# A change to a kernel

A Trainium2 kernel in raw Bass. Each change is traced through the code before it is run; then its result is given, and at the end why.

## The inputs

From the reference program:

~~~python
kernel_name = 'mk_prb_d1_jaxref_r8_040e68'
_drawn_inputs = setup_inputs
def setup_inputs(seed: int=0):
    np.random.seed(seed)
    _w = jnp.asarray
    def _L0_attn_setup():
        import jax, jax.numpy as jnp
        import numpy as np
        from jax import lax
        B, L, H = (2, 128, 256)
        E, N, TR, K = (512, 16, 128, 4)
        key = jax.random.key(seed)
        ks = jax.random.split(key, 10)
        s = lambda d: 1.0 / np.sqrt(d)
        return {'input_states': jax.random.normal(ks[0], (B, L, H), jnp.float32), 'W_in': jax.random.normal(ks[1], (H, 2 * E), jnp.float32) * s(H), 'conv_kernel': jax.random.normal(ks[2], (E, 1, K), jnp.float32) * s(K), 'conv_bias': jax.random.normal(ks[3], (E,), jnp.float32) * 0.01, 'W_x': jax.random.normal(ks[4], (E, TR + 2 * N), jnp.float32) * s(E), 'W_dt': jax.random.normal(ks[5], (TR, E), jnp.float32) * s(TR), 'b_dt': jax.random.normal(ks[6], (E,), jnp.float32) * 0.01, 'W_out': jax.random.normal(ks[7], (E, H), jnp.float32) * s(E), 'A_log': jax.random.uniform(ks[8], (E, N), jnp.float32, 0.0, 2.0), 'D': jax.random.normal(ks[9], (E,), jnp.float32)}
    _L0_attn_in = _L0_attn_setup()
    def _L0_ffn_setup():
        import jax, jax.numpy as jnp
        import numpy as np
        B, S, H, E, K, I = (2, 128, 256, 32, 8, 96)
        key = jax.random.key(seed)
        ks = jax.random.split(key, 5)
        scaled = lambda k, shp, fan: jax.random.normal(k, shp, jnp.float32) * fan ** (-0.5)
        return {'hidden_states': jax.random.normal(ks[0], (B, S, H), jnp.float32), 'router_w': scaled(ks[1], (E, H), H), 'w_gate': scaled(ks[2], (E, H, I), H), 'w_up': scaled(ks[3], (E, H, I), H), 'w_down': scaled(ks[4], (E, I, H), I)}
    _L0_ffn_in = _L0_ffn_setup()
    _d = {'L0_attn_input_states': _L0_attn_in['input_states'], 'L0_attn_W_in': _L0_attn_in['W_in'], 'L0_attn_conv_kernel': _L0_attn_in['conv_kernel'], 'L0_attn_conv_bias': _L0_attn_in['conv_bias'], 'L0_attn_W_x': _L0_attn_in['W_x'], 'L0_attn_W_dt': _L0_attn_in['W_dt'], 'L0_attn_b_dt': _L0_attn_in['b_dt'], 'L0_attn_W_out': _L0_attn_in['W_out'], 'L0_attn_A_log': _L0_attn_in['A_log'], 'L0_attn_D': _L0_attn_in['D'], 'L0_ffn_router_w': _L0_ffn_in['router_w'], 'L0_ffn_w_gate': _L0_ffn_in['w_gate'], 'L0_ffn_w_up': _L0_ffn_in['w_up'], 'L0_ffn_w_down': _L0_ffn_in['w_down']}
    _x0 = _d['L0_attn_input_states']
    _d['L0_attn_input_states'] = jax.random.normal(jax.random.fold_in(jax.random.key(seed), 1), (16, 256, 256), dtype=_x0.dtype)
    del _x0
    return _d
def setup_inputs(seed=0):
    import zlib
    import numpy as np
    out = dict(_drawn_inputs(seed))
    spreads = {}
    factors = {'L0_attn_conv_bias': 8.0, 'L0_attn_b_dt': 22.201}
    for name, (base, spread) in spreads.items():
        noise = np.random.default_rng([zlib.crc32(name.encode()), seed]).standard_normal(out[name].shape)
        drawn = base * np.exp(spread * noise) if base else spread * noise
        out[name] = jnp.asarray(drawn.astype(out[name].dtype))
    for name, factor in factors.items():
        out[name] = (out[name] * factor).astype(out[name].dtype)
    return out
~~~

## The kernel

This version passes the check below. Parts that the changes do not touch are left out, as marked.

~~~python
from contextlib import ExitStack
import concourse.bass as bass
from concourse import mybir
F32 = mybir.dt.float32
F32R = mybir.dt.float32r
ALU = mybir.AluOpType
ACT = mybir.ActivationFunctionType
AX_X = mybir.AxisListType.X
P = 128
def build(nc, x_d, w_in_d, conv_k_d, conv_b_d, w_x_d, w_dt_d, b_dt_d, w_out_d, a_log_d, d_d,
          router_d, w_gate_d, w_up_d, w_down_d, out_d):
    BLOCKS, T, H = x_d.shape
    E, NS = a_log_d.shape
# ... lines 14 to 16 left out
    TT, HT, ET = T // P, H // P, E // P
    UT = X * U // P
    PAIRS = UT // 2
    TOPK = 8
    assert (TT, HT, ET, R, NS) == (2, 2, 4, P, 16) and BLOCKS % 2 == 0 and UT == 24
    HALVES = [2, 2, 1, 0, 2, 2, 2, 2, 2, 1, 1, 1, 2, 1, 1, 2]
    AHEAD = 2
    assert HALVES[0] == 2 and len(HALVES) == NS and sum(HALVES) == 2 * PAIRS
    def halves(s):
        return range(sum(HALVES[:s]), sum(HALVES[:s + 1]))
    PAIR_AT = [s for p in range(PAIRS) for s in range(NS) if 2 * p + 1 in halves(s)]
    FRONT = ["xnT", "hid0", "hid1", "logits", "weightsT", "low", "dt0", "dt1", "C"]
    STEP = {"xnT": 1, "hid0": 2, "hid1": 3, "logits": 4, "weightsT": 8, "low": 9, "dt0": 10, "dt1": 11, "C": 12}
    TAP_STEP = (5, 6)
    GATE_STEP = (13, 14)
    BY_SCALAR = [name for name in FRONT if name not in ("xnT", "logits")]
    NF, NA = len(FRONT), len(BY_SCALAR)
# ... lines 34 to 39 stand in the diff
        for t in range(2):
            at = (2 * p + t) * P
            for e in range(at // U, (at + P - 1) // U + 1):
                found.append((t, max(e * U - at, 0), min((e + 1) * U - at, P), e))
        return found
    assert all(len(pieces(p)) == 4 for p in range(PAIRS)) and PAIRS % RING == 0
    with ExitStack() as ctx:
        def sb(name, shape, dtype=F32):
            return ctx.enter_context(nc.sbuf_tensor(name, shape, dtype))
        def pb(name, shape):
            return ctx.enter_context(nc.psum_tensor(name, shape, F32))
        def sem(name):
            return ctx.enter_context(nc.semaphore(name))
        w_gate = [sb(f"w_gate_{x}", [P, HT, UT * P], F32R) for x in ("hi", "lo")]
        w_up = [sb(f"w_up_{x}", [P, HT, UT * P], F32R) for x in ("hi", "lo")]
        w_in = [sb(f"w_in_{x}", [P, HT, 2 * E], F32R) for x in ("hi", "lo")]
        router = [sb(f"router_{x}", [P, HT, X], F32R) for x in ("hi", "lo")]
        w_x = sb("w_x", [P, ET, R + 2 * NS])
        w_dt = sb("w_dt", [P, E])
        w_out = sb("w_out", [P, ET, H])
        ident = sb("ident", [P, P])
        neg_a = sb("neg_a", [P, ET, NS])
# ... lines 62 to 75 left out
        expl = sb("expl", [P, TT, X])
        top = sb("top", [P, TT, TOPK])
        rest = sb("rest", [P, TT, X])
        topsum = sb("topsum", [P, TT])
        inv = sb("inv", [P, TT])
        rw = logit
        low = sb("low", [P, T])
        rwT = low[0:X, :]
        bcT = sb("bcT", [2 * NS, T])
        c_tok = sb("c_tok", [P, 2, TT, 2 * NS])
        PAD = TAPS - 1
        u2p = sb("u2p", [P, 2, ET, PAD + T])
        hp = u2p
        u2 = u2p[:, :, :, PAD:]
        dt = sb("dt", [P, 2, ET, T])
        conv = dt
        du2 = sb("du2", [P, 2, ET, T])
        tmp = du2
        gate2 = sb("gate2", [P, ET, T])
# ... lines 95 to 109 stand in the diff
        b_dram = nc.dram_tensor("b_dram", [2, NS, T], F32).ap()
        w_small_loaded = sem("w_small_loaded")
        w_front_loaded = sem("w_front_loaded")
        w_late_loaded = sem("w_late_loaded")
        staged = [sem(f"staged{k}") for k in range(len(staging))]
# ... lines 115 to 117 left out
        zeroed = sem("zeroed")
# ... lines 119 to 139 left out
        b_stored = sem("b_stored")
# ... lines 141 to 152 left out
        rw_loaded = [sem(f"rw_loaded{m}") for m in range(RING)]
        w_down_loaded = [sem(f"w_down_loaded{m}") for m in range(RING)]
        decay_ready = sem("decay_ready")
        b_ready = sem("b_ready")
# ... lines 157 to 170 stand in the diff
        stored = sem("stored")
        def wait_alone(eng, signal, value):
            if not isinstance(value, int):
                eng.wait_ge(started, 1)
            eng.wait_ge(signal, value)
        splits = [(w_in[0][:, k, :], w_in[1][:, k, :], w_in_d[k * P:(k + 1) * P, :]) for k in range(HT)]
        es, us = X // WGROUPS, X // WGROUPS * U
        for g in range(WGROUPS):
            for dst, src in ((w_gate, w_gate_d), (w_up, w_up_d)):
# ... lines 180 to 185 left out
        def staged_part(k):
            return staging[k % len(staging)][:, 0:splits[k][0].shape[1]]
# ... lines 188 to 192 left out
            for by in split:
                eng.wait_ge(by, count // 2)
        def first_pair(i, p=0):
# ... lines 196 to 201 stand in the diff
            body(0, 0, True, False)
            with eng.Fori(0, (BLOCKS - 2) // 2) as g:
                body(2 * g + 1, 1, False, False)
                body(2 * g + 2, 0, False, False)
            body(BLOCKS - 1, 1, False, True)
        block = ctx.enter_context(nc.Block())
        @block.sync
        def _(sp):
            def tokens(dram, i):
                one = dram[i, :, :] if isinstance(i, int) else dram[bass.ds(i, 1), :, :].rearrange("o t h -> (o t) h")
# ... lines 212 to 214 left out
            def load_rw(q, p):
                for t, lo, hi, e in pieces(p):
                    sp.dma_start(rw_rep[lo:hi, p % RING, t, :], rw_dram[q, e:e + 1, :].broadcast_to([hi - lo, T])).then_inc(rw_loaded[p % RING], 16)
            def load_down(p, tiles=(0, 1)):
                for t in tiles:
                    rows = w_down_d.rearrange("e i h -> (e i) h")[(2 * p + t) * P:(2 * p + t + 1) * P, :]
                    sp.dma_start(w_down[:, p % RING, t, :], rows).then_inc(w_down_loaded[p % RING], 16)
            load_x(0)
            sp.dma_start(router_rows, router_d).then_inc(w_small_loaded, 16)
            sp.dma_start(neg_a[:, :, :], a_log_d.rearrange("(c p) n -> p c n", p=P)).then_inc(w_small_loaded, 16)
# ... lines 225 to 227 left out
            for k, (hi, lo, src) in enumerate(splits):
                m = k % len(staging)
                if k >= len(staging):
                    sp.wait_ge(split[k % 2], (k - len(staging)) // 2 + 1)
# ... lines 232 to 253 left out
            def main(i, q, first, last, ahead):
                for p in range(PAIRS):
                    if p + 2 < PAIRS or not last:
                        if not (first and p == 0):
                            sp.wait_ge(pair_ready, i * PAIRS + p)
# ... lines 259 to 266 left out
                    if (p + 2 < PAIRS or not last) and not (first and p == 0):
                        sp.wait_ge(pair_used, i * PAIRS + p)
# ... lines 269 to 279 left out
            store(BLOCKS - 1)
            sp.wait_ge(stored, BLOCKS * 16)
            sp.wait_ge(rw_stored, BLOCKS * 16)
            sp.wait_ge(b_stored, BLOCKS * 16)
        @block.gpsimd
        def _(pool):
            pool.memset(minus_half[:, :], -0.5).then_inc(started, 1)
            pool.memset(eps[:, :], 1e-5).then_inc(started, 1)
            pool.memset(ident[:, :], 0.0).then_inc(zeroed, 1)
            pool.memset(hp[:, :, :, 0:PAD], 0.0).then_inc(zeroed, 1)
            pool.wait_ge(zeroed, 1)
            pool.affine_select(out=ident[:, :], in_=ident[:, :], compare_op=ALU.not_equal, fill=1.0, base=0,
                               pattern=[[-1, P]], channel_multiplier=1).then_inc(ident_ready, 1)
            def norm(i):
                pool.wait_ge(started, 2)
                pool.wait_ge(moments_ready, i + 1)
                pool.tensor_tensor(var_eps[:, :], moments[:, :, 1], eps[:, :], ALU.add).then_inc(var_ready, 1)
                pool.wait_ge(var_ready, i + 1)
                pool.tensor_tensor(rstd[:, :], var_eps[:, :], minus_half[:, :], ALU.pow).then_inc(rstd_ready, 1)
# ... lines 299 to 312 stand in the diff
                pool.wait_ge(rw_loaded[p % RING], (i * (PAIRS // RING) + p // RING + 1) * 4 * 16)
                pool.wait_ge(pair_mul, i * PAIRS + p + 1)
                pool.tensor_tensor(moe[:, p % RING, :, :], moe[:, p % RING, :, :], rw_rep[:, p % RING, :, :], ALU.mult).then_inc(pair_ready, 1)
            def tap_1(i, q):
# ... lines 317 to 323 stand in the diff
                split_lo(pool, k)
                if k == 3:
# ... lines 326 to 343 stand in the diff
                        weigh(i, PAIR_AT.index(s - 1))
                    elif s == 0 and not first:
                        weigh(i - 1, PAIRS - 1)
                    if not last and s == 4:
                        tap_1(i + 1, 1 - q)
                    if not last and s == 14:
                        step_input(i + 1, 1 - q)
            blocks(pool, main)
            weigh(BLOCKS - 1, PAIRS - 1)
            gated(BLOCKS - 1, 1)
        @block.scalar
        def _(act):
            act.wait_ge(w_small_loaded, 6 * 16)
            act.activation(neg_a[:, :, :], neg_a[:, :, :], ACT.Exp).then_inc(a_exp, 1)
            act.wait_ge(router_turned, 1)
            act.activation(router[0][:, :, :], front_ps[:, 0, 0:HT * X].rearrange("p (k e) -> p k e", k=HT), ACT.Copy).then_inc(router_hi, 1)
# ... lines 360 to 378 stand in the diff
                    act.activation(xnT[0][:, q, :, :], front_ps[:, :, :], ACT.Copy).then_inc(xnT_hi, 1)
                elif name in ("hid0", "hid1"):
                    e = 2 * (name == "hid1")
                    if first_pair(i) and name == "hid0":
                        act.wait_ge(zeroed, 2)
                    act.activation(hp[:, q, e:e + 2, PAD:], front_ps[:, :, :], ACT.Copy).then_inc(front_read_a, 1)
                elif name == "weightsT":
                    act.activation(rwT, front_ps[0:X, 0, :], ACT.Copy).then_inc(front_read_a, 1)
                    act.wait_ge(front_read_a, read_a(i, name))
                    act.dma_start(rw_dram[q, :, :], rwT).then_inc(rw_stored, 16)
                elif name == "low":
                    act.wait_ge(rw_stored, (i + 1) * 16)
                    act.activation(low[:, :], front_ps[:, 0, :], ACT.Copy, scale=0.5)
                    if not first_pair(i):
                        act.wait_ge(b_stored, i * 16)
                    act.activation(bcT[:, :], front_ps[0:2 * NS, 1, :], ACT.Copy, scale=0.5).then_inc(front_read_a, 1)
                    act.wait_ge(front_read_a, read_a(i, name))
                    act.dma_start(b_dram[q, :, :], bcT[0:NS, :]).then_inc(b_stored, 16)
                elif name == "C":
                    act.activation(c_tok[:, q, :, :], front_ps[:, 0, 0:TT * 2 * NS].rearrange("p (t n) -> p t n", t=TT),
                                   ACT.Copy, scale=0.25).then_inc(front_read_a, 1)
                elif name in ("dt0", "dt1"):
                    e = 2 * (name == "dt1")
                    for j in range(2):
                        last = act.activation(conv[:, q, e + j, :], front_ps[:, j, :], ACT.Identity, bias=b_dt[:, e + j:e + j + 1])
                    last.then_inc(front_read_a, 1)
# ... lines 405 to 411 stand in the diff
                act.activation(expl[:, :, :], logit[:, :, :], ACT.Exp).then_inc(expl_ready, 1)
            def conv_first(i, q):
                act.wait_ge(front_read_a, read_a(i, "hid1"))
                for e in range(ET):
                    act.activation(tmp[:, q, e, :], hp[:, q, e, 1:1 + T], ACT.Copy, scale=conv_k[:, e, 1:2])
                for e in range(ET):
                    last = act.activation(conv[:, q, e, :], hp[:, q, e, 0:T], ACT.Identity, bias=conv_b[:, e:e + 1], scale=conv_k[:, e, 0:1])
                last.then_inc(z_ready, 1)
            def conv_silu(i, q):
                act.wait_ge(conv_step, i * 3 + 3)
                act.activation(tmp[:, q, :, :], conv[:, q, :, :], ACT.Tanh, scale=0.5).then_inc(conv_tanh, 1)
            def minus_abs_exp(i, q):
# ... lines 424 to 426 left out
                act.activation(tmp[:, q, :, :], tmp[:, q, :, :], ACT.Exp, scale=-1.0).then_inc(soft_step, 1)
            def softplus(i, q):
                act.wait_ge(soft_step, 3 * i + 2)
# ... lines 430 to 440 stand in the diff
                for name in FRONT:
                    if STEP[name] == s:
# ... lines 443 to 451 left out
            for s in range(NS):
                front_at(s, 0, 0)
                for k in SPLIT_AT[s]:
                    act.wait_ge(staged[k % len(staging)], (k // len(staging) + 1) * 16)
                    act.activation(splits[k][0], staged_part(k), ACT.Copy).then_inc(split_hi, 1)
# ... lines 457 to 472 stand in the diff
                        front_at(s, i + 1, 1 - q)
                    if s in GATE_STEP:
                        gate(i, GATE_STEP.index(s))
                    c = (s - 1) // BCH
                    if s % BCH == 1 and (c + 2 < CHUNKS or not last):
                        if c + 2 == CHUNKS:
                            wait_alone(act, b_stored, (i + 2) * 16)
                        act.wait_ge(b_ready, i * NS + (c + 1) * BCH)
                        load_b(q if c + 2 < CHUNKS else 1 - q, (c + 2) % CHUNKS)
# ... lines 482 to 487 stand in the diff
            dve.wait_ge(a_exp, 1)
            dve.tensor_scalar(neg_a[:, :, :], neg_a[:, :, :], -1.0, None, ALU.mult).then_inc(a_ready, 1)
            dve.tensor_scalar(d_quarter[:, :], d_quarter[:, :], 0.25, None, ALU.mult).then_inc(a_ready, 1)
            def norm(i):
                dve.wait_ge(x_loaded, (i + 1) * 16)
                for c in range(TT):
# ... lines 494 to 496 left out
                for c in range(TT):
                    last = dve.bn_aggr(moments[:, c, :], stats[:, c, :])
                last.then_inc(moments_ready, 1)
            def normed(i):
                dve.wait_ge(rstd_ready, i + 1)
                for c in range(TT):
                    last = dve.tensor_scalar(x_in[:, c, :], x_in[:, c, :], moments[:, c, 0:1], rstd[:, c:c + 1],
                                             ALU.subtract, ALU.mult)
# ... lines 505 to 508 left out
            def logits(i):
                ps = front_ps[:, 0, 0:TT * X].rearrange("p (t e) -> p t e", t=TT)
                dve.wait_ge(front_filled, filled(i, "logits"))
                dve.tensor_reduce(lmax[:, :], ps, AX_X, ALU.max).then_inc(lmax_ready, 1)
                dve.wait_ge(lmax_ready, 2 * i + 1)
                dve.tensor_tensor(logit[:, :, :], ps, lmax[:, :, None].broadcast_to([P, TT, X]), ALU.subtract).then_inc(lmax_ready, 1)
            def route(i):
# ... lines 516 to 522 left out
                dve.tensor_reduce(topsum[:, :], top[:, :, :], AX_X, ALU.add).then_inc(rw_step, 1)
                dve.wait_ge(rw_step, 3 * i + 1)
                dve.reciprocal(inv[:, :], topsum[:, :]).then_inc(rw_step, 1)
                dve.scalar_tensor_tensor(out=rest[:, :, :], in0=rest[:, :, :], scalar=0.0, in1=expl[:, :, :],
                                         op0=ALU.is_lt, op1=ALU.mult).then_inc(rw_step, 1)
                dve.wait_ge(rw_step, 3 * i + 3)
                if not (isinstance(i, int) and i == 0):
                    dve.wait_ge(front_filled, filled(i - 1, "weightsT"))
                dve.scalar_tensor_tensor(out=rw[:, :, :], in0=rest[:, :, :], scalar=0.5,
                                         in1=inv[:, :, None].broadcast_to([P, TT, X]), op0=ALU.mult, op1=ALU.mult).then_inc(rw_ready, 1)
            def gate(i, half):
                dve.wait_ge(gate_tanh, 2 * i + half + 1)
                g = gate2[:, 2 * half:2 * half + 2, :]
                dve.scalar_tensor_tensor(out=g, in0=g, scalar=1.0, in1=front_ps[:, :, :], op0=ALU.add, op1=ALU.mult).then_inc(gate_read, 1)
            def taps(i, q, k):
                dve.wait_ge(conv_step, 3 * i + k - 1)
                for e in range(ET):
                    last = dve.scalar_tensor_tensor(out=conv[:, q, e, :], in0=hp[:, q, e, k:k + T], scalar=conv_k[:, e, k:k + 1],
                                                    in1=conv[:, q, e, :], op0=ALU.mult, op1=ALU.add)
                last.then_inc(conv_step, 1)
            def silu(i, q):
                dve.wait_ge(conv_tanh, i + 1)
                dve.scalar_tensor_tensor(out=u2[:, q, :, :], in0=tmp[:, q, :, :], scalar=1.0, in1=conv[:, q, :, :],
                                         op0=ALU.add, op1=ALU.mult).then_inc(u2_ready, 1)
            def steps(i, q):
# ... lines 548 to 580 stand in the diff
                dve.tensor_tensor(res[:, :, :], res[:, :, :], out_ps[:, :, :], ALU.add).then_inc(res_ready, 1)
            def front_at(s, i, q):
# ... lines 583 to 586 left out
                if s == 5:
                    logits(i)
                if s == 7:
                    route(i)
                if s in TAP_STEP:
                    taps(i, q, 2 + TAP_STEP.index(s))
# ... lines 593 to 600 left out
                    split_lo(dve, k)
            def main(i, q, first, last):
                for s in range(NS):
                    if s - 1 in GATE_STEP:
# ... lines 605 to 619 stand in the diff
                        pair(i - 1, PAIRS - 1)
                    if not last:
                        front_at(s, i + 1, 1 - q)
                    if s == 2 and not first:
                        total(i - 1)
# ... lines 625 to 632 stand in the diff
            pe.wait_ge(ident_ready, 1)
            pe.wait_ge(w_small_loaded, 6 * 16)
            for k in range(HT):
                last = pe.transpose(front_ps[:, 0, k * X:(k + 1) * X], router_rows[:, k * P:(k + 1) * P], ident[0:X, 0:X])
            last.then_inc(router_turned, 1)
            def split_product(out, w, x, start=True, stop=True):
                terms = [(k, a, b) for k in range(HT) for a, b in ((0, 0), (0, 1), (1, 0))]
                for at, (k, a, b) in enumerate(terms):
                    last = pe.matmul(out, w(a, k), x(b, k), start=(at == 0), stop=(at == len(terms) - 1))
                return last
            def front(name, i, q):
                if name == "xnT":
                    if first_pair(i):
                        pe.wait_ge(router_ready, 1)
                    elif not (isinstance(i, int) and i == 1):
                        pe.wait_ge(gate_read, 2 * (i - 1))
                    pe.wait_ge(xn_ready, i + 1)
                    for h in range(HT):
                        for c in range(TT):
# ... lines 652 to 682 left out
                elif name == "C":
                    pe.wait_ge(front_read_a, read_a(i, "dt1"))
                    for c in range(TT):
                        last = pe.matmul(front_ps[:, 0, c * 2 * NS:(c + 1) * 2 * NS], bcT[:, c * P:(c + 1) * P],
                                         ident[0:2 * NS, 0:2 * NS], start=True, stop=True)
                elif name in ("dt0", "dt1"):
# ... lines 689 to 693 left out
            def gate(i, q, half, last):
                if half == 0:
                    if not last:
                        pe.wait_ge(front_read_a, read_a(i + 1, "C"))
# ... lines 698 to 701 left out
                for j in range(2):
                    m = ET + 2 * half + j
# ... lines 704 to 725 stand in the diff
                    group = (2 * p + 1) * WGROUPS // UT
# ... lines 727 to 738 stand in the diff
                if p == 0 and not first_pair(i):
                    pe.wait_ge(res_ready, i)
                for j in range(2):
                    for c in range(TT):
                        last = pe.matmul(out_ps[:, c, :], moe[:, p % RING, j, c * P:(c + 1) * P], w_down[:, p % RING, j, :],
                                         start=(p == 0 and j == 0 and c == 0), stop=False, skip_group_check=True)
                last.then_inc(pair_used, 1)
# ... lines 746 to 757 stand in the diff
                    for which in range(2):
                        pair_in(0, 0, int(name == "C"), which)
# ... lines 760 to 768 stand in the diff
                            pair_in(i, q, p, which)
                        if which == 1 and p >= 2:
# ... lines 771 to 780 stand in the diff
                        if not last and STEP[name] == s:
                            front(name, i + 1, 1 - q)
                    if s in GATE_STEP:
# ... lines 784 to 793 stand in the diff
        'L0_ffn_w_gate', 'L0_ffn_w_up', 'L0_ffn_w_down']
def kernel(**inputs):
# ... lines 796 to 810 left out
~~~

## The check

Each version is built for the chip and then run in the instruction-level simulator with its race detector on. The run must end, and the outputs must be finite and agree with the reference within bounds. A version can fail by a data race, a semaphore race, a deadlock, NaN or inf, wrong values, a read of memory that it has not written, or a refusal by the build. The simulator fills memory that was never written with NaN and refuses most reads of bytes that still belong to an earlier tile. The race detector takes semaphore waits and drains, with what follows from them, as order. Queue order serves between TensorE's matmuls and transposes, except in the row-tile case below; on another engine it does not order a compute instruction's write after an earlier compute instruction's read, whatever the distance. It also counts as data races, when nothing orders them, two engines on one PSUM bank and 32-partition quadrant, reads included; two matmuls from different row tiles of one tiling mode into one bank and quadrant; and two Pool instructions in which different Q7 cores both read or both write the same 16 partitions, the cores being counted from each operand's start partition. A wait on an engine's compute instruction covers its earlier compute instructions. Most reads of SBUF or PSUM bytes last written under another tensor's name are refused, padding included.

## Change 1, to the kernel above

~~~diff
--- before.py
+++ after.py
@@ -34,6 +34,8 @@
     BCH = 2
     CHUNKS = NS // BCH
     RING = 3
+    STATES = 4
+    BANKS = 3
     WGROUPS = 4
     def pieces(p):
         found = []
@@ -95,15 +97,15 @@
         b_rep = sb("b_rep", [P, 2, BCH, T])
         rw_rep = sb("rw_rep", [P, RING, 2, T])
         w_down = sb("w_down", [P, RING, 2, H])
-        decay = sb("decay", [P, 2, ET, T])
-        state = sb("state", [P, 2, ET, T])
+        state = sb("state", [P, STATES, ET, T])
         acc = sb("acc", [P, TT, E])
         moe = sb("moe", [P, RING, 2, T])
         res = sb("res", [P, TT, H])
-        staging = [x[:, m, :, :].rearrange("p e t -> p (e t)") for x in (decay, state) for m in range(2)]
+        staging = [state[:, m, :, :].rearrange("p e t -> p (e t)") for m in range(STATES)]
         router_rows = acc[0:X, 0, 0:H]
-        pair_ps = pb("pair_ps", [P, 2, 2, 2, T])
-        turn_ps = pb("turn_ps", [P, TT, E])
+        pair_ps = pb("pair_ps", [P, BANKS, 2, T])
+        decay = pb("decay", [P, 2, 2, T])
+        turn_ps = pb("turn_ps", [P, E])
         out_ps = pb("out_ps", [P, TT, H])
         front_ps = pb("front_ps", [P, 2, T])
         rw_dram = nc.dram_tensor("rw_dram", [2, X, T], F32).ap()
@@ -157,14 +159,17 @@
         scanned = sem("scanned")
         turned = sem("turned")
         added = sem("added")
-        pair_filled = sem("pair_filled")
+        gate_in = sem("gate_in")
+        up_in = sem("up_in")
         pair_tanh = sem("pair_tanh")
         pair_mul = sem("pair_mul")
         pair_ready = sem("pair_ready")
         pair_used = sem("pair_used")
         y_turned = sem("y_turned")
-        y_step = sem("y_step")
+        gate_done = sem("gate_done")
+        y_summed = sem("y_summed")
         y_ready = sem("y_ready")
+        decay_zeroed = sem("decay_zeroed")
         out_filled = sem("out_filled")
         res_loaded = sem("res_loaded")
         res_ready = sem("res_ready")
@@ -196,6 +201,10 @@
             return isinstance(i, int) and i == 0 and p == 0
         def filled(i, name):
             return i * NF + FRONT.index(name) + 1
+        def bank(p, which):
+            return pair_ps[:, (2 * p + which) % BANKS, :, :]
+        def half_at(i, n, h):
+            return (i * NS + n) * 2 + h + 1
         def read_a(i, name):
             return i * NA + BY_SCALAR.index(name) + 1
         def blocks(eng, body):
@@ -299,14 +308,15 @@
             def step_input(i, q):
                 pool.wait_ge(dt_ready, i + 1)
                 pool.tensor_tensor(du2[:, q, :, :], u2[:, q, :, :], dt[:, q, :, :], ALU.mult).then_inc(du_ready, 1)
-            def state_input(i, q, n, m):
+            def state_input(i, q, n):
+                m = n % STATES
                 if n == 0:
                     pool.wait_ge(du_ready, i + 1)
                 if n % BCH == 0:
                     c = n // BCH
                     pool.wait_ge(b_loaded[c % 2], (i * (CHUNKS // 2) + c // 2 + 1) * 16)
-                if not (isinstance(i, int) and i == 0 and n < 2):
-                    pool.wait_ge(turned, i * NS + n - 1)
+                if not (isinstance(i, int) and i == 0 and n < STATES):
+                    pool.wait_ge(turned, half_at(i, n - STATES, 1))
                 pool.tensor_tensor(state[:, m, :, :], du2[:, q, :, :],
                                    b_rep[:, n // BCH % 2, n % BCH, :][:, None, :].broadcast_to([P, ET, T]), ALU.mult).then_inc(b_ready, 1)
             def weigh(i, p):
@@ -317,7 +327,7 @@
                 pool.wait_ge(z_ready, i + 1)
                 pool.tensor_tensor(conv[:, q, :, :], conv[:, q, :, :], tmp[:, q, :, :], ALU.add).then_inc(conv_step, 1)
             def gated(i, q):
-                pool.wait_ge(y_ready, 2 * i + 1)
+                pool.wait_ge(y_summed, 2 * i + 2)
                 pool.tensor_tensor(u2[:, q, :, :], u2[:, q, :, :], gate2[:, :, :], ALU.mult).then_inc(y_ready, 1)
             norm(0)
             for k in range(1, len(splits), 2):
@@ -326,18 +336,18 @@
                     tap_1(0, 0)
             step_input(0, 0)
             wait_split(pool, len(splits))
-            pool.memset(decay[:, :, :, 0:1], 0.0).then_inc(zeroed, 1)
-            state_input(0, 0, 0, 0)
+            state_input(0, 0, 0)
+            state_input(0, 0, 1)
             def main(i, q, first, last):
                 for s in range(NS):
                     if s == 1:
                         weigh(i, 0)
                         if not first:
                             gated(i - 1, 1 - q)
-                    if s < NS - 1:
-                        state_input(i, q, s + 1, (s + 1) % 2)
+                    if s < NS - 2:
+                        state_input(i, q, s + 2)
                     elif not last:
-                        state_input(i + 1, 1 - q, 0, 0)
+                        state_input(i + 1, 1 - q, s + 2 - NS)
                     if not last and s == 0:
                         norm(i + 1)
                     if s > 1 and s - 1 in PAIR_AT:
@@ -360,19 +370,20 @@
             def load_b(q, c):
                 src = b_dram[q, c * BCH:(c + 1) * BCH, :]
                 act.dma_start(b_rep[:, c % 2, :, :], src[None, :, :].broadcast_to([P, BCH, T])).then_inc(b_loaded[c % 2], 16)
-            def decays(i, q, n, m):
-                if n == 0:
+            def decays(i, q, n, h):
+                if n == 0 and h == 0:
                     act.wait_ge(dt_ready, i + 1)
-                if not (isinstance(i, int) and i == 0 and n < 2):
-                    act.wait_ge(scanned, i * NS + n - 1)
-                for e in range(ET):
-                    last = act.activation(decay[:, m, e, 1:T], dt[:, q, e, 1:T], ACT.Exp, scale=neg_a[:, e, n:n + 1])
+                if not (isinstance(i, int) and i == 0 and n == 0):
+                    act.wait_ge(scanned, half_at(i, n - 1, h))
+                for j in range(2):
+                    e = 2 * h + j
+                    last = act.activation(decay[:, h, j, 1:T], dt[:, q, e, 1:T], ACT.Exp, scale=neg_a[:, e, n:n + 1])
                 last.then_inc(decay_ready, 1)
             def pair(i, p):
-                act.wait_ge(pair_filled, i * PAIRS + p + 1)
+                act.wait_ge(gate_in, i * PAIRS + p + 1)
                 if not (isinstance(i, int) and i == 0 and p < RING):
                     act.wait_ge(pair_used, i * PAIRS + p - RING + 1)
-                act.activation(moe[:, p % RING, :, :], pair_ps[:, p % 2, 0, :, :], ACT.Tanh, scale=0.5).then_inc(pair_tanh, 1)
+                act.activation(moe[:, p % RING, :, :], bank(p, 0), ACT.Tanh, scale=0.5).then_inc(pair_tanh, 1)
             def front(name, i, q):
                 act.wait_ge(front_filled, filled(i, name))
                 if name == "xnT":
@@ -405,7 +416,7 @@
             def gate(i, half):
                 act.wait_ge(gate_filled, 2 * i + half + 1)
                 if half == 0 and not first_pair(i):
-                    act.wait_ge(y_ready, 2 * i)
+                    act.wait_ge(y_ready, i)
                 act.activation(gate2[:, 2 * half:2 * half + 2, :], front_ps[:, :, :], ACT.Tanh, scale=0.5).then_inc(gate_tanh, 1)
             def router_exp(i):
                 act.wait_ge(lmax_ready, i * 2 + 2)
@@ -430,11 +441,10 @@
                 act.activation(tmp[:, q, :, :], tmp[:, q, :, :], ACT.Ln, bias=1.0).then_inc(soft_step, 1)
             def first_state(i, q):
                 if not (isinstance(i, int) and i == 0):
-                    act.wait_ge(y_turned, i)
+                    act.wait_ge(y_turned, 2 * i)
                 for c in range(TT):
-                    act.wait_ge(turned, i * NS + 1)
-                    last = act.activation(acc[:, c, :], turn_ps[:, c, :], ACT.Copy, scale=c_tok[:, q, c, NS:NS + 1])
-                last.then_inc(added, 1)
+                    act.wait_ge(turned, half_at(i, 0, c))
+                    act.activation(acc[:, c, :], turn_ps[:, :], ACT.Copy, scale=c_tok[:, q, c, NS:NS + 1]).then_inc(added, 1)
             def front_at(s, i, q):
                 if s == 12:
                     softplus(i, q)
@@ -457,16 +467,17 @@
             act.wait_ge(b_stored, 16)
             for c in range(2):
                 load_b(0, c)
-            act.wait_ge(zeroed, 3)
-            decays(0, 0, 0, 0)
+            for h in range(2):
+                decays(0, 0, 0, h)
             def main(i, q, first, last):
                 for s in range(NS):
-                    if s < NS - 1:
-                        decays(i, q, s + 1, (s + 1) % 2)
-                    elif not last:
-                        decays(i + 1, 1 - q, 0, 0)
-                    if s in PAIR_AT:
-                        pair(i, PAIR_AT.index(s))
+                    for h in range(2):
+                        if s < NS - 1:
+                            decays(i, q, s + 1, h)
+                        elif not last:
+                            decays(i + 1, 1 - q, 0, h)
+                        if h == 0 and s in PAIR_AT:
+                            pair(i, PAIR_AT.index(s))
                     if s == 1:
                         first_state(i, q)
                     if not last:
@@ -482,6 +493,7 @@
             blocks(act, main)
         @block.vector
         def _(dve):
+            dve.memset(decay[:, :, :, 0:1], 0.0).then_inc(decay_zeroed, 1)
             dve.wait_ge(router_hi, 1)
             dve.tensor_tensor(router[1][:, :, :], front_ps[:, 0, 0:HT * X].rearrange("p (k e) -> p k e", k=HT),
                               router[0][:, :, :].bitcast(F32), ALU.subtract).then_inc(router_ready, 1)
@@ -548,33 +560,36 @@
                 dve.wait_ge(soft_step, 3 * i + 3)
                 dve.scalar_tensor_tensor(out=dt[:, q, :, :], in0=conv[:, q, :, :], scalar=0.0, in1=tmp[:, q, :, :],
                                          op0=ALU.max, op1=ALU.add).then_inc(dt_ready, 1)
-            def scan(i, n, m):
-                dve.wait_ge(decay_ready, i * NS + n + 1)
-                dve.wait_ge(b_ready, i * NS + n + 1)
-                h = state[:, m, :, :].rearrange("p e t -> p (e t)")
-                dve.tensor_tensor_scan(h, decay[:, m, :, :].rearrange("p e t -> p (e t)"), h, 0.0,
+            def scan(i, n, h):
+                if first_pair(i) and n == 0 and h == 0:
+                    dve.wait_ge(decay_zeroed, 1)
+                dve.wait_ge(decay_ready, half_at(i, n, h))
+                if h == 0:
+                    dve.wait_ge(b_ready, i * NS + n + 1)
+                x = state[:, n % STATES, 2 * h:2 * h + 2, :].rearrange("p e t -> p (e t)")
+                dve.tensor_tensor_scan(x, decay[:, h, :, :].rearrange("p e t -> p (e t)"), x, 0.0,
                                        ALU.mult, ALU.add).then_inc(scanned, 1)
-            def add_state(i, q, n):
-                for c in range(TT):
-                    dve.wait_ge(turned, i * NS + n + 1)
-                    scale = c_tok[:, q, c, NS + n:NS + n + 1]
-                    dve.wait_ge(added, i * NS + n)
-                    last = dve.scalar_tensor_tensor(out=acc[:, c, :], in0=turn_ps[:, c, :], scalar=scale,
-                                                    in1=acc[:, c, :], op0=ALU.mult, op1=ALU.add)
-                last.then_inc(added, 1)
+            def add_state(i, q, n, c):
+                dve.wait_ge(turned, half_at(i, n, c))
+                scale = c_tok[:, q, c, NS + n:NS + n + 1]
+                dve.wait_ge(added, half_at(i, n - 1, c))
+                dve.scalar_tensor_tensor(out=acc[:, c, :], in0=turn_ps[:, :], scalar=scale,
+                                         in1=acc[:, c, :], op0=ALU.mult, op1=ALU.add).then_inc(added, 1)
             def pair(i, p):
                 dve.wait_ge(pair_tanh, i * PAIRS + p + 1)
                 m = moe[:, p % RING, :, :]
-                dve.scalar_tensor_tensor(out=m, in0=m, scalar=1.0, in1=pair_ps[:, p % 2, 0, :, :],
-                                         op0=ALU.add, op1=ALU.mult).then_inc(y_step, 1)
-                dve.wait_ge(y_step, i * PAIRS + p + 1)
-                dve.tensor_tensor(m, m, pair_ps[:, p % 2, 1, :, :], ALU.mult).then_inc(pair_mul, 1)
-            def gated_sum(i, q):
-                dve.wait_ge(y_turned, i + 1)
-                for e in range(ET):
+                dve.scalar_tensor_tensor(out=m, in0=m, scalar=1.0, in1=bank(p, 0),
+                                         op0=ALU.add, op1=ALU.mult).then_inc(gate_done, 1)
+                dve.wait_ge(up_in, i * PAIRS + p + 1)
+                dve.wait_ge(gate_done, i * PAIRS + p + 1)
+                dve.tensor_tensor(m, m, bank(p, 1), ALU.mult).then_inc(pair_mul, 1)
+            def gated_sum(i, q, h):
+                dve.wait_ge(y_turned, 2 * i + h + 1)
+                for j in range(2):
+                    e = 2 * h + j
                     last = dve.scalar_tensor_tensor(out=u2[:, q, e, :], in0=u2[:, q, e, :], scalar=d_quarter[:, e:e + 1],
-                                                    in1=turn_ps[:, e // 2, (e % 2) * T:(e % 2 + 1) * T], op0=ALU.mult, op1=ALU.add)
-                last.then_inc(y_ready, 1)
+                                                    in1=turn_ps[:, j * T:(j + 1) * T], op0=ALU.mult, op1=ALU.add)
+                last.then_inc(y_summed, 1)
             def total(i):
                 dve.wait_ge(out_filled, i + 1)
                 dve.wait_ge(res_loaded, (i + 1) * 16)
@@ -605,15 +620,16 @@
                         gate(i, GATE_STEP.index(s - 1))
                     if s == 1:
                         pair(i, 0)
-                        if not first:
-                            gated_sum(i - 1, 1 - q)
-                    scan(i, s, s % 2)
+                    for h in range(2):
+                        scan(i, s, h)
+                        if s > 1:
+                            add_state(i, q, s - 1, h)
+                        elif s == 0 and not first:
+                            add_state(i - 1, 1 - q, NS - 1, h)
+                        elif s == 1 and not first:
+                            gated_sum(i - 1, 1 - q, h)
                     if s == 0 and not last:
                         norm(i + 1)
-                    if s > 1:
-                        add_state(i, q, s - 1)
-                    elif s == 0 and not first:
-                        add_state(i - 1, 1 - q, NS - 1)
                     if s > 1 and s - 1 in PAIR_AT:
                         pair(i, PAIR_AT.index(s - 1))
                     elif s == 0 and not first:
@@ -625,8 +641,10 @@
             blocks(dve, main)
             end = BLOCKS - 1
             pair(end, PAIRS - 1)
-            add_state(end, 1, NS - 1)
-            gated_sum(end, 1)
+            for c in range(TT):
+                add_state(end, 1, NS - 1, c)
+            for h in range(2):
+                gated_sum(end, 1, h)
             total(end)
         @block.tensor
         def _(pe):
@@ -704,22 +722,25 @@
                     done = split_product(front_ps[:, j, :], lambda a, k: w_in[a][:, k, m * P:(m + 1) * P],
                                          lambda b, k: xnT[b][:, q, k, :])
                 done.then_inc(gate_filled, 1)
-            def turn(i, n, m):
-                pe.wait_ge(scanned, i * NS + n + 1)
-                if n > 0:
-                    pe.wait_ge(added, i * NS + n)
-                elif not (isinstance(i, int) and i == 0):
-                    pe.wait_ge(y_ready, 2 * i - 1)
-                for c in range(TT):
-                    for e in range(ET):
-                        last = pe.transpose(turn_ps[:, c, e * P:(e + 1) * P], state[:, m, e, c * P:(c + 1) * P], ident[:, :])
+            def turn(i, n, c):
+                if c == 0:
+                    pe.wait_ge(scanned, half_at(i, n, 1))
+                if c == 1 or n > 0:
+                    pe.wait_ge(added, half_at(i, n, c) - 1)
+                elif not first_pair(i):
+                    pe.wait_ge(y_summed, 2 * i)
+                for e in range(ET):
+                    last = pe.transpose(turn_ps[:, e * P:(e + 1) * P], state[:, n % STATES, e, c * P:(c + 1) * P], ident[:, :])
                 last.then_inc(turned, 1)
-            def turn_y(i):
-                pe.wait_ge(added, (i + 1) * NS)
-                for e in range(ET):
+            def turn_y(i, h):
+                if h == 0:
+                    pe.wait_ge(added, half_at(i, NS - 1, 1))
+                else:
+                    pe.wait_ge(y_summed, 2 * i + 1)
+                for j in range(2):
                     for c in range(TT):
-                        at = (e % 2) * T + c * P
-                        last = pe.transpose(turn_ps[:, e // 2, at:at + P], acc[:, c, e * P:(e + 1) * P], ident[:, :])
+                        at, e = j * T + c * P, 2 * h + j
+                        last = pe.transpose(turn_ps[:, at:at + P], acc[:, c, e * P:(e + 1) * P], ident[:, :])
                 last.then_inc(y_turned, 1)
             def pair_in(i, q, p, which):
                 if isinstance(i, int) and i == 0:
@@ -727,12 +748,13 @@
                     wait_split(pe, HT + (group + 1) * 2 * HT)
                 if which == 0 and not (isinstance(i, int) and i == 0 and p < 2):
                     pe.wait_ge(pair_mul, i * PAIRS + p - 1)
+                if which == 1 and not first_pair(i, p):
+                    pe.wait_ge(gate_done, i * PAIRS + p)
                 for j in range(2):
                     t = 2 * p + j
-                    last = split_product(pair_ps[:, p % 2, which, j, :], lambda a, k: (w_gate, w_up)[which][a][:, k, t * P:(t + 1) * P],
+                    last = split_product(bank(p, which)[:, j, :], lambda a, k: (w_gate, w_up)[which][a][:, k, t * P:(t + 1) * P],
                                          lambda b, k: xnT[b][:, q, k, :])
-                if which == 1:
-                    last.then_inc(pair_filled, 1)
+                last.then_inc(up_in if which else gate_in, 1)
             def pair_out(i, p):
                 pe.wait_ge(w_down_loaded[p % RING], (i * (PAIRS // RING) + p // RING + 1) * 2 * 16)
                 pe.wait_ge(pair_ready, i * PAIRS + p + 1)
@@ -746,12 +768,19 @@
             def project_y(i, q):
                 if isinstance(i, int) and i == 0:
                     pe.wait_ge(w_late_loaded, 16)
-                pe.wait_ge(y_ready, 2 * i + 2)
+                pe.wait_ge(y_ready, i + 1)
                 for e in range(ET):
                     for c in range(TT):
                         last = pe.matmul(out_ps[:, c, :], u2[:, q, e, c * P:(c + 1) * P], w_out[:, e, :],
                                          start=False, stop=(e == ET - 1), skip_group_check=True)
                 last.then_inc(out_filled, 1)
+            def second(i, s, first):
+                if s == 0 and not first:
+                    turn(i - 1, NS - 1, 1)
+                elif s == 1 and not first:
+                    turn_y(i - 1, 1)
+                elif s > 1:
+                    turn(i, s - 1, 1)
             for name in FRONT:
                 front(name, 0, 0)
                 if name in ("logits", "C"):
@@ -760,9 +789,11 @@
             def main(i, q, first, last):
                 for s in range(NS):
                     if s == 0 and not first:
-                        turn(i - 1, NS - 1, 1)
-                    if s > 2:
-                        turn(i, s - 1, (s - 1) % 2)
+                        turn(i - 1, NS - 1, 0)
+                    if s == 1 and not first:
+                        turn_y(i - 1, 0)
+                    if s > 1:
+                        turn(i, s - 1, 0)
                     for h in halves(s):
                         p, which = h // 2, h % 2
                         if not (first and p < AHEAD):
@@ -771,10 +802,13 @@
                             pair_out(i, p - 2)
                         elif which == 1 and not first:
                             pair_out(i - 1, PAIRS - 2 + p)
-                        if s == 1 and h == min(halves(1)) and not first:
-                            turn_y(i - 1)
-                    if s in (1, 2):
-                        turn(i, s - 1, (s - 1) % 2)
+                        if h == min(halves(s)):
+                            second(i, s, first)
+                    if not halves(s):
+                        second(i, s, first)
+                    if s == 1:
+                        for c in range(TT):
+                            turn(i, 0, c)
                     if s == 2 and not first:
                         project_y(i - 1, 1 - q)
                     for name in FRONT:
@@ -784,10 +818,12 @@
                         gate(i, q, GATE_STEP.index(s), last)
             blocks(pe, main)
             end = BLOCKS - 1
-            turn(end, NS - 1, 1)
+            for c in range(TT):
+                turn(end, NS - 1, c)
             pair_out(end, PAIRS - 2)
             pair_out(end, PAIRS - 1)
-            turn_y(end)
+            for h in range(2):
+                turn_y(end, h)
             project_y(end, 1)
 _INS = ['L0_attn_input_states', 'L0_attn_W_in', 'L0_attn_conv_kernel', 'L0_attn_conv_bias', 'L0_attn_W_x',
         'L0_attn_W_dt', 'L0_attn_b_dt', 'L0_attn_W_out', 'L0_attn_A_log', 'L0_attn_D', 'L0_ffn_router_w',
~~~

### Trace

1. The hunks, in order.
 - Constants: `STATES = 4`, `BANKS = 3`.
 - Buffers: the SBUF `decay` is dropped and `state` grows from 2 to 4 slots. `staging` becomes the four state slots. In PSUM, `pair_ps` has 3 banks, `decay` is new with `[P, 2, 2, T]`, and `turn_ps` is `[P, E]`.
 - Semaphores: `pair_filled` becomes `gate_in` and `up_in`; `y_step` becomes `gate_done`; `y_summed` and `decay_zeroed` are new.
 - Helpers `bank` and `half_at`.
 - Pool: `state_input` takes its slot as `n % STATES`, waits on `turned` in halves, and runs two steps ahead. `gated` waits on `y_summed`. The decay memset goes.
 - Scalar: `decays` by half, `pair` on `gate_in`, `gate` on `y_ready >= i`, `first_state` by half, loop order.
 - Vector: memset of decay column 0, `scan`, `add_state`, `pair` and `gated_sum` by half, loop order and tail.
 - Tensor: `turn` and `turn_y` by half, `pair_in` with a wait on `gate_done`, `project_y`, `second`, loop order and tail.

2. Space and operands. T = 256, so one `[2, T]` fp32 slice is 2048 bytes, one bank. PSUM: 3 (pair) + 2 (decay) + 1 (turn, 512 columns) + 1 (out) + 1 (front) = 8 banks, exactly what the Trainium skill's PSUM page gives. SBUF: two slots of `decay` go and two of `state` come, so nothing grows. Scalar and Vector writes to `decay` are fp32, which PSUM allows. The scan takes only `decay` from PSUM, and `x` lies in SBUF, so one PSUM input is used. No refusal here.

3. Decay banks: could Scalar write bank h while Vector reads it? `half_at(i,n,h)` is `(i*16+n)*2+h+1`. Scalar writes (i,n,h) after `scanned >= half_at(i, n-1, h)`. For (0,1,0) that is 1, the first scan; for (0,7,1) it is 14; for (1,0,1) it is `(16-1)*2+2` = 32, the last scan of block 0. Vector scans after `decay_ready >= half_at(i, n, h)`, and Scalar's increments run h = 0, 1 for each n. Column 0 is filled by Vector's first instruction. Scalar's first `decays` waits for `dt_ready`, which comes from a later Vector instruction, so the memset is covered; the scan itself waits on `decay_zeroed`. Ordered.

4. Pair banks: half number 2p+which uses bank (2p+which) % 3, and 24 halves divide by 3, so blocks join evenly. Gate p replaces up p-2: `pair_mul >= i*PAIRS + p - 1` is exactly pair p-2's product. Up p replaces gate p-1: `gate_done >= i*PAIRS + p`, whose increment follows Vector's wait on `pair_tanh`, so both readers are done. Only first uses of banks 0, 2 and 1 are exempt.

5. Does the early fill of pair 1 hang? In Tensor's prologue, after "C", `pair_in(0,0,1,1)` waits for `gate_done >= 1`. That comes from Vector `pair(0, 0)` at s = 1, which needs Scalar's tanh at s = 0, which needs `gate_in >= 1`. Pair 0 was filled after "logits", with both halves issued, so `up_in >= 1` holds too. Scans (0,0,0) and (0,0,1) need only decays and Pool's product. No printed line on that route needs Tensor past "C". It opens.

6. `turn_ps` and `acc`. `turn(i,n,0)` waits `added >= half_at(i,n,0)-1`, the second half of n-1; `turn(i,n,1)` waits for the first half of n. For n = 0 of later blocks, c = 0 waits `y_summed >= 2*i`. `turn_y(i,0)` waits `added >= half_at(i,15,1)`, and its second half waits `y_summed >= 2*i+1`. `first_state` waits `y_turned >= 2*i` before it overwrites `acc`. `added` is raised by Scalar for n = 0 and by Vector for the rest, but Vector's add for n = 1 needs `turned` for (i,1,0), which Tensor issues only after both Scalar increments. One reader of the bank at a time.

7. `y_ready` now rises once a block, from `gated`: `gate` waits `>= i` and `project_y` waits `>= i+1`, and `gated` waits `y_summed >= 2*i+2`. These agree.

8. State slots. `state_input(i, q, n)` writes slot n % 4 after `turned >= half_at(i, n-4, 1)`, the last transpose of the old content: n = 4 of block 0 waits 2, and n = 0 of block 1 waits `(16-4)*2+2` = 26, step 12 of block 0. Prologue staging is released by `wait_split(pool, len(splits))` before the first product. The slot reuse is sound.

9. The lead of `state_input` on Pool. The prologue issues `step_input(0, 0)`, then n = 0 and n = 1. In `main`, `if s < NS - 2: state_input(i, q, s + 2)` covers s = 0..13, that is n = 2..15. At s = 14 the `elif not last:` branch gives `state_input(i + 1, 1 - q, 0)`, and at s = 15 it gives n = 1.
 Question: is the next block's `du2` there at s = 14? For n == 0 the function starts with `pool.wait_ge(du_ready, i + 1)`, with i already the next block. From block 0 the wait is `du_ready >= 2`.

10. Who raises `du_ready`? The printed increment is in `step_input`: `pool.tensor_tensor(du2[:, q, :, :], ...).then_inc(du_ready, 1)`, on Pool itself. The prologue call brings it to 1. The next call is in `main`, unchanged, at the end of the loop body: `if not last and s == 14:` / `step_input(i + 1, 1 - q)`. In the same trip s = 14 the `state_input` branch stands above it. So Pool's order at s = 14 of block 0 is: wait `du_ready >= 2`, product for n = 0, then `weigh` if s-1 = 13 is in `PAIR_AT`, then `step_input(1, 1)`, which would raise `du_ready` to 2. The wait stands in front of its own increment on one instruction stream.

11. Can anything else open it? Before the change the n = 0 call for the next block fell at s = 15, after `step_input` at s = 14; moving the lead from one step to two carried it over that line. `HALVES` sums to 2, 4, 5, 5, 7, 9, 11, 13, 15, 16, 17, 18, 20, 21, 22, 24, so `PAIR_AT` is 0, 1, 4, 5, 6, 7, 8, 9, 11, 12, 14, 15; the weigh calls do not touch `du_ready`. The declaration of `du_ready` is left out, and no printed line of another engine raises it. Only Pool computes `du2` in the printed lines, so another increment would be out of place.

12. Does the run get to s = 14 of block 0? Pool's earlier waits there are on `b_loaded`, `turned` and `pair_mul`, whose producers run in the order traced in steps 3 to 8. Block 0 is called with `last` False, so the branch is taken on every schedule. After that Pool issues nothing: Vector's `scan(1, 0, 0)` waits for `b_ready >= 17`, Pool having reached 16 with n = 15, and Scalar, Tensor and the DMA queues stop behind it. A circular wait in the first block.

13. Weighing. The PSUM layout, the ring of three banks, the half-step counts and the slot reuse close on the printed waits, so no earlier race, wrong operand or unwritten read is found. The fault that is certain is step 10: `state_input` for the next block waits on `du_ready`, which Pool raises only further down the same trip. The forecast is a hang at step 14 of block 0.

Verdict before the run: it deadlocks (chance of passing: 3 in 100).

### Result

The version deadlocked.

~~~text
DeadlockException: Deadlock detected!
simulate(): machine quiescent with 32 timeline(s) still parked — deadlock:
  core 0 I-131: parked on SemWait { wait: SyncWait { sync_type: semaphore, id: 163, ant_name: Some("pair_used"), wait_mode: sem_ge_imm, wait_value: Some(2), wait_reg: None }, receive_overhead_ns: 0 }
  core 0 I-1711: parked on SemWait { wait: SyncWait { sync_type: semaphore, id: 155, ant_name: Some("scanned"), wait_mode: sem_ge_imm, wait_value: Some(13), wait_reg: None }, receive_overhead_ns: 8 }
  core 0 I-2973: parked on SemWait { wait: SyncWait { sync_type: semaphore, id: 156, ant_name: Some("turned"), wait_mode: sem_ge_imm, wait_value: Some(10), wait_reg: None }, receive_overhead_ns: 11 }
  core 0 I-4689: parked on SemWait { wait: SyncWait { sync_type: semaphore, id: 165, ant_name: Some("gate_done"), wait_mode: sem_ge_imm, wait_value: Some(3), wait_reg: None }, receive_overhead_ns: 29 }
[cut]
~~~

## Trying a fix

At s = 5 of block 0 HALVES gives Tensor halves 7 and 8. It stands in pair_in(0, 0, 3, 1) on gate_done >= 3, which Vector raises in pair(0, 2), after that step's adds. Vector stands in add_state(0, 0, 4, 1) on turned >= 10; turn(0, 4, 1) is in second, behind half 7. Scalar (scanned >= 13) wants scan(0, 6, 0); pair_used >= 2 wants pair_out(0, 1), also behind half 7. The change's new gate_done wait before second closes this, likewise at s = 6, 7, 8, 9. Where the first half is an up half, second must precede it; gate-first steps keep their overlap. Step 10's du_ready cycle, hidden later at s = 14, is the same slip: step_input must precede state_input.

~~~diff
--- before.py
+++ after.py
@@ -345,4 +345,6 @@
                         if not first:
                             gated(i - 1, 1 - q)
+                    if not last and s == 14:
+                        step_input(i + 1, 1 - q)
                     if s < NS - 2:
                         state_input(i, q, s + 2)
@@ -357,6 +359,4 @@
                     if not last and s == 4:
                         tap_1(i + 1, 1 - q)
-                    if not last and s == 14:
-                        step_input(i + 1, 1 - q)
             blocks(pool, main)
             weigh(BLOCKS - 1, PAIRS - 1)
@@ -797,4 +797,6 @@
                     for h in halves(s):
                         p, which = h // 2, h % 2
+                        if which == 1 and h == min(halves(s)):
+                            second(i, s, first)
                         if not (first and p < AHEAD):
                             pair_in(i, q, p, which)
@@ -803,5 +805,5 @@
                         elif which == 1 and not first:
                             pair_out(i - 1, PAIRS - 2 + p)
-                        if h == min(halves(s)):
+                        if which == 0 and h == min(halves(s)):
                             second(i, s, first)
                     if not halves(s):
~~~

At s = 5 to 9 Tensor now gives turned its second half first, needing only Vector's first add, so Vector reaches pair and gate_done rises. At s = 14 du_ready rises before Pool waits for it; products 14 and 15 are already issued, so Vector can reach dt_ready. No count, buffer or wait changes. The remaining risk is a left-out wait around dt_ready, or a race that the early hang hid; the printed counts give none, so a pass is likely. Chance of passing: 83 in 100.

The patched version passed the check.

The pass bears out both moves together; neither was run alone, nor the patched version on a chip. The patch cures the deadlock. It gives up the fill between the two turns wherever an up half comes first: s = 4 to 9, 11 and 14, of which 4, 11 and 14 did not need it. By the printed order, placing Vector's `pair` between its two adds would open that ring too; that was not run. `du_ready` had its own cause: the longer lead of `state_input`.

## Why change 1 failed

The rule, from the code and the message: a wait in an in-order stream must not need what that stream issues later. Before the change an up fill had no wait of its own, and at these steps the whole `turn` preceded the fills. The same rule holds within Pool alone: its own increment must precede its wait.

A chip would hang as well: the Trainium skill's page on debugging hangs names unsatisfiable semaphore waits as a cause.

The trace in hindsight. The outcome was reached by a wrong cause: steps 9 to 12 decided it on `du_ready`. That self-wait is real in the code, but the first run stopped earlier and never reached it; the patched version removes it by placing `step_input` before `state_input` at s = 14.
Step 12: "whose producers run in the order traced", "the branch is taken on every schedule" and "Pool having reached 16 with n = 15" are false. Pool stops at s = 5 in weigh of pair 2, `pair_mul >= 3`, with `b_ready` at 8. Its list of Pool's earlier waits is also incomplete: `weigh` waits on `rw_loaded`, `norm(1)` at s = 0 on `moments_ready` and `var_ready`, and `tap_1` at s = 4 on `z_ready`.
Step 13: "a hang at step 14 of block 0" is false; it is step 5. That "the ring of three banks" closes on the printed waits is false too: its `gate_done` wait is the one that hangs.
Steps 4 and 6 checked counts, not whether `second` stood behind `pair_in`. The patched version's pass shows no race in the later steps, which the first run left open.

To carry over. When a change adds or moves a wait, or splits or reorders the work around one, check that the wait's producer does not need, directly or through other streams, something that the waiting stream issues later. Go trip by trip from the first before settling on a later fault.
